# A change to a kernel

A Trainium2 kernel in raw Bass. Each change is traced through the code before it is run; then its result is given, and at the end why.

## The inputs

The reference program's inputs, by name, type and shape:

~~~text
x: float32 [8, 256, 256]
cond_1024: float32 [8, 256]
ctx_1024: float32 [8, 256, 256]
L0_xcond_q_mu: float32 [1, 1, 256]
L0_xcond_q_logsig: float32 [1, 1, 256]
L0_xcond_lnkv_g: float32 [256]
L0_xcond_lnkv_b: float32 [256]
L0_xcond_lnq_g: float32 [256]
L0_xcond_lnq_b: float32 [256]
L0_xcond_lnm_g: float32 [256]
L0_xcond_lnm_b: float32 [256]
L0_xcond_lnp_g: float32 [256]
L0_xcond_lnp_b: float32 [256]
L0_xcond_wk: float32 [256, 256]
L0_xcond_bk: float32 [256]
L0_xcond_wv: float32 [256, 256]
L0_xcond_bv: float32 [256]
L0_xcond_wq: float32 [256, 256]
L0_xcond_bq: float32 [256]
L0_xcond_wu: float32 [256, 256]
L0_xcond_bu: float32 [256]
L0_xcond_w1: float32 [256, 256]
L0_xcond_b1: float32 [256]
L0_xcond_w2: float32 [256, 256]
L0_xcond_b2: float32 [256]
L0_ffn_W_fc: float32 [1024, 256]
L0_ffn_ln_w: float32 [1024]
L0_ffn_ln_b: float32 [1024]
L0_ffn_W_proj: float32 [256, 1024]
~~~

## The kernel

This version passes the check below. Parts that the changes do not touch are left out, as marked.

~~~python
from contextlib import ExitStack
import concourse.bass as bass
from concourse import mybir
F32 = mybir.dt.float32
F16 = mybir.dt.float16
ALU = mybir.AluOpType
ACT = mybir.ActivationFunctionType
AX = mybir.AxisListType
B, N, K, D, H = 8, 256, 256, 256, 1024
ROUNDS = 3
P = 128
C2 = D // P
J2 = N // P
HT = H // P
HALF = 512
LOGIT_SCALE = float(D) ** 0.5
EPS_ATTN = 1e-8
LN_EPS = 1e-5
EPS_TERNARY = 1e-6
STEPS = 2 * B
LEAD = 6
CHUNK = 2 * H * D // P // (ROUNDS - 1) // B
RING = 2
COL = {name: C2 * i for i, name in enumerate(
    ["lnkv_g", "lnkv_b", "lnq_g", "lnm_g", "lnm_b", "bk", "bv", "b1"])}
COL_LNB = C2 * len(COL)
NCOL = COL_LNB + HT
ROW = {name: D * i for i, name in enumerate(["bu", "q_mu", "q_logsig", "lnp_g", "lnp_b", "b2"])}
ROWS_EARLY = 3 * D
ROW_LNW = D * len(ROW)
ROW_COND = ROW_LNW + H
NROW = ROW_COND + B * D
def build(nc, x, ctx_in, w_nat, w_tr, w_fc_t, w_proj_t, cols, rows, out):
    with ExitStack() as stack:
        def sb(name, shape, dt=F32):
            return stack.enter_context(nc.sbuf_tensor(name, [P] + shape, dt))
        def sem(name):
            return stack.enter_context(nc.semaphore(name))
        ps_t = [stack.enter_context(nc.psum_tensor(f"ps_t{i}", [P, HALF], F32)) for i in range(2)]
        ps_mid = [stack.enter_context(nc.psum_tensor(f"ps_mid{i}", [P, HALF], F32)) for i in range(2)]
        ps_low = [stack.enter_context(nc.psum_tensor(f"ps_low{i}", [P, 2, HALF], F32)) for i in range(2)]
        X = sb("X", [B, J2, D])
        S = sb("S", [B, J2, D])
        Y = sb("Y", [B, J2, D])
        XH = sb("XH", [B, J2, D])
        KT = sb("KT", [B, C2, N])
        V = sb("V", [B, J2, D + 2])
        XT = sb("XT", [2, C2, K])
        PR = sb("PR", [4, J2, K])
        GT = sb("GT", [4, C2, K])
        wn = sb("wn", [5, C2, D])
        wt = sb("wt", [3, C2, D])
        Wkq = sb("Wkq", [C2, D])
        Wvu = sb("Wvu", [C2, D])
        wf = sb("wf", [2 * H * D // P])
        w3 = sb("w3", [2 * H * D // P], F16)
        below = sb("below", [CHUNK])
        colv = sb("colv", [NCOL])
        rowv = sb("rowv", [NROW])
        vbias = sb("vbias", [J2, D])
        lnb_out = sb("lnb_out", [J2, D])
        ident = sb("ident", [P])
        ones = sb("ones", [P])
        bcol = sb("bcol", [C2, P])
        lnbh = sb("lnbh", [HT], F16)
        lnbl = sb("lnbl", [HT], F16)
        lnb_row = sb("lnb_row", [D])
        ckv = sb("ckv", [4, 1])
        kgain = sb("kgain", [C2])
        kbias = sb("kbias", [C2])
        b1fold = sb("b1fold", [C2])
        absum = sb("absum", [2])
        thr = sb("thr", [2, 2])
        nmax = sb("nmax", [B, J2])
        rsum = sb("rsum", [B, J2])
        rinv = sb("rinv", [B, J2])
        cinv = sb("cinv", [B, J2, 1])
        mhalf = sb("mhalf", [J2])
        cond_row = rowv[:, ROW_COND:].rearrange("p (b d) -> p b d", b=B)
        def row(name):
            return rowv[:, ROW[name]:ROW[name] + D]
        def col(name, c):
            return colv[:, COL[name] + c:COL[name] + c + 1]
        WK, WV, WU, W1, W2 = range(5)
        TK, TQ, TV = range(3)
# ... lines 86 to 89 left out
        GC = KT[:, :, :, :].rearrange("p b c n -> p (b c n)")[:, 2 * H:4 * H].rearrange("p (r h) -> p r h", r=2)
        XR = PR[:, 0:2]
        vf = V[:, :, :, :].rearrange("p b j d -> p (b j d)")
        def halves(at, n):
            return vf[:, at:at + n // 2].bitcast(F16)
# ... lines 95 to 177 left out
            def __init__(self, name, slots, used, per_item):
                self.slots = slots
                self.used, self.per_item = used, per_item
                self.st = sb(f"{name}_st", [slots, J2, 6])
                self.mv = sb(f"{name}_mv", [slots, J2, 2])
                self.ve = sb(f"{name}_ve", [slots, J2])
                self.nm = sb(f"{name}_nm", [slots, J2])
                self.ab = sb(f"{name}_ab", [slots, 2, J2])
                self.stats_done = sem(f"{name}_stats_done")
                self.moments = sem(f"{name}_moments")
                self.chain = sem(f"{name}_chain")
                self.coef = sem(f"{name}_coef")
# ... lines 190 to 195 left out
        def flat(t, b):
            return t[:, b].rearrange("p j d -> p (j d)")
        def early(n):
            return isinstance(n, int) and n < 2
        def pairs(eng, step, start=0, lo=1, hi=B // 2 - 1):
            for b in range(start, 2 * lo):
                step(b, b % 2, b, None)
            with eng.Fori(lo, hi) as i:
                for u in range(2):
                    step(2 * i + u, u, None, None)
            for b in range(2 * hi, B):
                step(b, b % 2, None, b)
        def in_rounds(eng, step):
            for s in range(LEAD):
                step(0, s, False)
            with eng.Fori(0, ROUNDS - 1) as t:
                for s in range(LEAD, STEPS + LEAD):
                    step(t, s, False)
            for s in range(LEAD, STEPS + LEAD):
                step(ROUNDS - 1, s, True)
        def item(t, s, lag, last):
            i = s - lag
            if i < 0 or (last and i >= STEPS):
                return None
            return t + (i // STEPS), (i // B) % 2, i % B
        def ring(t, half, b):
            return t * STEPS + (B + half * B + b)
        T_FFN = B + ROUNDS * STEPS
        FFN_STEP = STEPS + 1
        def bn_rows(dve, ln, at, tiles):
            dve.sem_inc(dve_held, 1)
            for j in range(J2):
                dve.bn_stats(ln.st[:, at, j], tiles[:, j]).then_inc(ln.stats_done, 1)
        def bn_sum(dve, ln, n, at):
            if ln.slots == 2 and not early(n):
                dve.wait_ge(ln.coef, n - 1)
            dve.wait_ge(ln.stats_done, J2 * n + J2)
            dve.sem_inc(dve_held, 1)
            for j in range(J2):
                dve.bn_aggr(ln.mv[:, at, j], ln.st[:, at, j]).then_inc(ln.moments, 1)
        def ln_coef(pool, ln, n, at, shift=True):
            if ln.slots == 2 and not early(n):
                pool.wait_ge(ln.used, (n - 1) * ln.per_item)
            pool.wait_ge(ln.moments, J2 * n + J2)
            pool.sem_inc(pool_held, 1)
            pool.tensor_scalar(ln.ve[:, at], ln.mv[:, at, :, 1], LN_EPS, None, ALU.add).then_inc(ln.chain, 1)
            if not shift:
                pool.wait_ge(ln.chain, n + 1)
                pool.tensor_tensor(ln.ab[:, at, 0], ln.ve[:, at], mhalf[:], ALU.pow).then_inc(ln.coef, 1)
                return
            pool.tensor_scalar(ln.nm[:, at], ln.mv[:, at, :, 0], -1.0, None, ALU.mult).then_inc(ln.chain, 1)
            pool.wait_ge(ln.chain, n * 3 + 2)
            pool.tensor_tensor(ln.ab[:, at, 0], ln.ve[:, at], mhalf[:], ALU.pow).then_inc(ln.chain, 1)
            pool.wait_ge(ln.chain, n * 3 + 3)
            pool.tensor_tensor(ln.ab[:, at, 1], ln.nm[:, at], ln.ab[:, at, 0], ALU.mult).then_inc(ln.coef, 1)
        def ln_apply(act, ln, n, at, src, dst, ready):
            act.wait_ge(ln.coef, n + 1)
            for j in range(J2):
                last = act.activation(dst[:, j], src[:, j], ACT.Identity,
                                      bias=ln.ab[:, at, 1, j:j + 1], scale=ln.ab[:, at, 0, j:j + 1])
            last.then_inc(ready, 1)
        def centre_gain(dve, ln, n, at, src, dst, gain, done):
            dve.wait_ge(ln.moments, J2 * n + J2)
            for j in range(J2):
                dve.scalar_tensor_tensor(out=dst[:, j], in0=src[:, j], scalar=ln.mv[:, at, j, 0:1], in1=gain,
                                         op0=ALU.subtract, op1=ALU.mult).then_inc(done, 1)
        def rstd_shift(dve, ln, n, at, src, dst, shift, done, ready):
            dve.wait_ge(ln.coef, n + 1)
            dve.wait_ge(done, J2 * n + J2)
            for j in range(J2):
                dve.scalar_tensor_tensor(out=dst[:, j], in0=src[:, j], scalar=ln.ab[:, at, 0, j:j + 1], in1=shift,
                                         op0=ALU.mult, op1=ALU.add).then_inc(ready, 1)
        def blocks_t(pe, dst, src):
            for c in range(C2):
                for j in range(J2):
                    last = pe.transpose(dst[:, c * K + j * P:c * K + (j + 1) * P],
                                        src[:, j, c * P:(c + 1) * P], ident[:])
            last.then_inc(t_ready, 1)
        def product(pe, dst, lhs_t, rhs, n=D):
            for m in range(2):
                for c in range(2):
                    last = pe.matmul(dst(m), lhs_t[:, c, m * P:(m + 1) * P], rhs[:, c, 0:n],
                                     start=(c == 0), stop=(c == 1))
            return last
        def side(ps):
            return lambda m: ps[:, m * D:(m + 1) * D]
        def copy_xt(act, s, u):
            act.wait_ge(t_ready, s + 1)
            act.wait_ge(mid_ready, s + 1)
            act.activation(XT[:, u].rearrange("p c k -> p (c k)"), ps_t[u][:], ACT.Copy).then_inc(t_copied, 1)
        FOLD_CK, FOLD_CV, FOLD_KQ, FOLD_K, FOLD_V, FOLD_ALL = 1, 2, 4, 8, 12, 15
        TERN_ALL = (ROUNDS - 1) * B
# ... lines 288 to 306 left out
        def _(pool):
            pool.memset(ident[:], 0.0).then_inc(consts, 1)
            pool.memset(ones[:], 1.0).then_inc(consts, 1)
            pool.memset(mhalf[:], -0.5).then_inc(consts, 1)
            pool.memset(V[:, :, :, D:D + 1], 1.0).then_inc(consts, 1)
            pool.wait_ge(consts, 1)
            pool.affine_select(out=ident[:], in_=ident[:], compare_op=ALU.not_equal, fill=1.0, base=0,
                               pattern=[[-1, P]], channel_multiplier=1).then_inc(consts, 1)
            pool.wait_ge(consts, 5)
            def prologue(b, u, first, last):
                if last is None:
                    ln_coef(pool, lnc, b + 2, u)
                if first is None or first >= 1:
                    ln_coef(pool, lni, b - 1, 1 - u)
                if last is None or last < B - 1:
                    ln_coef(pool, lnx, b + 1, 1 - u, shift=False)
            ln_coef(pool, lnc, 0, 0)
            ln_coef(pool, lnc, 1, 1)
            ln_coef(pool, lnx, 0, 0, shift=False)
            pairs(pool, prologue)
            ln_coef(pool, lni, B - 1, 1)
            def rstd_g(r, rt):
                if not early(r):
                    pool.wait_ge(o_done, r - 1)
                pool.wait_ge(sq_done, 2 * r + 2)
                pool.sem_inc(pool_held, 1)
                pool.tensor_scalar(grstd[:, rt, 0:1], qsum[:, rt, 0:1], qsum[:, rt, 1:2], H * LN_EPS,
                                   ALU.add, ALU.add).then_inc(g_chain, 1)
                pool.wait_ge(g_chain, 2 * r + 1)
                pool.tensor_tensor(grstd[:, rt, 1:2], grstd[:, rt, 0:1], mhalf[:, 0:1], ALU.pow).then_inc(g_chain, 1)
                pool.wait_ge(g_chain, 2 * r + 2)
                pool.sem_inc(pool_held, 1)
                pool.tensor_scalar(grstd[:, rt, 2:3], grstd[:, rt, 1:2], float(H) ** 0.5, None, ALU.mult)\
                    .then_inc(grstd_ready, 1)
            def ffn(b, u, rt, last=None):
                if rt == 0:
                    rstd_g(2 * b - 1, 1)
                else:
                    if last is None:
                        ln_coef(pool, lnf, b + 2, u, shift=False)
                    rstd_g(2 * b, 0)
                    pool.wait_ge(xf_ready, 2 * b + 2)
                    pool.sem_inc(pool_held, 1)
                    pool.tensor_tensor(flat(X, b), flat(X, b), lnb_out[:].rearrange("p j d -> p (j d)"),
                                       ALU.add).then_inc(x1_shifted, 1)
            def into_ffn(s):
                if (b := s - LEAD) < B:
                    for j in range(J2):
                        pool.tensor_tensor(X[:, b, j], X[:, b, j], row("lnp_b"), ALU.add).then_inc(x_shifted, 1)
                if s in (STEPS - 2, STEPS):
                    k = (s - STEPS + 2) // 2
                    ln_coef(pool, lnf, k, k, shift=False)
                if s == FFN_STEP + 1:
                    pool.wait_ge(lnb_copied, 3)
                    ffn(0, 0, 1)
            def rounds(t, s, last):
                if s == 0:
                    pool.wait_ge(rows_in, 16)
                    for b in range(B):
                        pool.tensor_tensor(cond_row[:, b], cond_row[:, b], row("b2"), ALU.add).then_inc(c_ready, 1)
                    pool.wait_ge(c_ready, B)
                if last:
                    into_ffn(s)
                if it := item(t, s, -3, last):
                    r, half, b = it
                    if half == 0 and s + 3 >= STEPS:
                        ln_coef(pool, lnq, (r - 1) * B + b, b)
                if it := item(t, s, 3, last):
                    r, half, b = it
                    ln_coef(pool, lnp if half else lnm, r * B + b, b)
                if it := item(t, s, 4, last):
                    r, half, b = it
                    if half == 0:
                        pool.wait_ge(xm_ready, r * B + (b + 1))
                        for j in range(J2):
                            pool.tensor_tensor(S[:, b, j], S[:, b, j], cond_row[:, b], ALU.add)\
                                .then_inc(s_shifted, 1)
                    else:
                        pool.wait_ge(p_scaled, r * (J2 * B) + (J2 * b + J2))
                        if last:
                            pool.wait_ge(x_shifted, J2 * b + J2)
                            for j in range(J2):
                                pool.tensor_tensor(X[:, b, j], X[:, b, j], XH[:, b, j], ALU.add)\
                                    .then_inc(x1_ready, 1)
                        else:
                            for j in range(J2):
                                pool.tensor_tensor(Y[:, b, j], XH[:, b, j], row("lnp_b"), ALU.add)\
                                    .then_inc(y_ready, 1)
            in_rounds(pool, rounds)
            def both(b, u, first, last):
                ffn(b, u, 0, last)
                ffn(b, u, 1, last)
            pairs(pool, both, start=1)
            rstd_g(2 * B - 1, 1)
        @block.scalar
        def _(act):
            def load(dst, src, s):
                act.dma_start(dst, src).then_inc(s, 16)
            load(wn[:, WK].rearrange("p c d -> p (c d)"), w_nat[0], wkq_in)
            load(colv[:], cols, cols_in)
            load(wt[:, TK:TQ + 1].rearrange("p w c d -> p w (c d)"), w_tr[0:2].rearrange("w p n -> p w n"), wkq_in)
            load(wn[:, WV:WU + 1].rearrange("p w c d -> p w (c d)"), w_nat[1:3].rearrange("w p n -> p w n"), wvu_in)
            load(wt[:, TV].rearrange("p c d -> p (c d)"), w_tr[2], wvu_in)
            load(rowv[:, 0:ROWS_EARLY], rows[0:ROWS_EARLY].rearrange("(a n) -> a n", a=1)
                 .broadcast_to([P, ROWS_EARLY]), bu_in)
            act.sem_inc(t_copied, RING)
            act.sem_inc(mid_read, 2 * RING)
            ln_apply(act, lnc, 0, 0, S[:, 0], XR[:, 0], xc_ready)
            act.wait_ge(bu_in, 16)
            act.activation(row("q_logsig"), row("q_logsig"), ACT.Exp).then_inc(sig_ready, 1)
            copy_xt(act, 0, 0)
            ln_apply(act, lnc, 1, 1, S[:, 1], XR[:, 1], xc_ready)
            def prologue(b, u, first, last):
                if last is None or last < B - 1:
                    copy_xt(act, b + 1, 1 - u)
                if last is None:
                    ln_apply(act, lnc, b + 2, u, S[:, b + 2], XR[:, u], xc_ready)
                act.wait_ge(w_fold, FOLD_K)
                act.wait_ge(mid_ready, b + (1 + RING))
                for c in range(C2):
                    act.activation(KT[:, b, c], ps_mid[u][:, c * N:(c + 1) * N], ACT.Identity,
                                   bias=kbias[:, c:c + 1], scale=kgain[:, c:c + 1]).then_inc(mid_read, 1)
                if first is None or first >= 1:
                    ln_apply(act, lni, b - 1, 1 - u, Y[:, b - 1], XH[:, b - 1], xq_ready)
            pairs(act, prologue)
            ln_apply(act, lni, B - 1, 1, Y[:, B - 1], XH[:, B - 1], xq_ready)
            def copy_high(b, u):
                act.wait_ge(t_ready, b + (T_FFN + 1))
                if not early(b):
                    act.wait_ge(f1_ready, 4 * b - 4)
                act.activation(XTh[:, u].rearrange("p c k -> p (c k)"), ps_t[0][:], ACT.Copy).then_inc(xth_ready, 1)
            def gelu_half(r, rt, h):
                act.wait_ge(f1_ready, 2 * r + (h + 1))
                if not early(r):
                    act.wait_ge(gc_done, 2 * r - 2)
                act.activation(Gf[:, rt, h * HALF:(h + 1) * HALF], ps_mid[h][:], ACT.Gelu,
                               accum_out=gsum[:, rt, h:h + 1]).then_inc(gelu_done, 1)
            def square_half(r, rt, h):
                act.wait_ge(gneg_ready, r + 1)
                if not early(r):
                    act.wait_ge(grstd_ready, r - 1)
                act.activation(flat(XH, 2 * rt + h), Gf[:, rt, h * HALF:(h + 1) * HALF], ACT.Square, bias=gneg[:, rt:rt + 1],
                               accum_out=qsum[:, rt, h:h + 1]).then_inc(sq_done, 1)
            def high_half(r, rt, h):
                act.wait_ge(tg_ready, 2 * r + (h + 1))
                if not early(r):
                    act.wait_ge(o_ready, r - 1)
                act.activation(GTh[:, rt, 4 * h:4 * h + 4].rearrange("p t k -> p (t k)"), ps_low[rt][:, h],
                               ACT.Copy).then_inc(gth_ready, 1)
            def ffn(b, u, rt, last=None):
                r = 2 * b + rt
                gelu_half(r, rt, 0)
                gelu_half(r, rt, 1)
                if not (isinstance(r, int) and r == 0):
                    high_half(r - 1, 1 - rt, 0)
                    high_half(r - 1, 1 - rt, 1)
                square_half(r, rt, 0)
                square_half(r, rt, 1)
                if rt == 0 and (last is None or last < B - 1):
                    copy_high(b + 1, 1 - u)
            def into_ffn(s):
                if s == STEPS:
                    copy_high(0, 0)
                if s in (FFN_STEP, FFN_STEP + 1):
                    ffn(0, 0, s - FFN_STEP)
            def rounds(t, s, last):
                if it := item(t, s, 0, last):
                    r, half, b = it
                    copy_xt(act, ring(r, half, b), b % 2)
                if s in (1, 2) and isinstance(t, int) and t == 0 and not last:
                    act.wait_ge(ffn_in, 32)
                    raw = wf[:, (s - 1) * C2 * H:s * C2 * H]
                    act.activation(w3[:, (s - 1) * C2 * H:s * C2 * H], raw, ACT.Abs,
                                   accum_out=absum[:, s - 1:s]).then_inc(mag_ready, 1)
                if it := item(t, s, -2, last):
                    r, half, b = it
                    if half == 0 and s + 2 >= STEPS:
                        ln_apply(act, lnq, (r - 1) * B + b, b, Y[:, b], XH[:, b], xq_ready)
                if it := item(t, s, 4, last):
                    r, half, b = it
                    if half == 0:
                        ln_apply(act, lnm, r * B + b, b, S[:, b], XH[:, b], xm_ready)
                    else:
                        ln_apply(act, lnp, r * B + b, b, S[:, b], XH[:, b], xp_ready)
                if it := item(t, s, 1, last):
                    r, half, b = it
                    n = ring(r, half, b)
                    dst = PR if half == 0 else GT
                    if half == 0:
                        act.wait_ge(max_ready, r * B + (b + 1))
                    else:
                        act.wait_ge(mid_ready, n + (1 + RING))
                    if b >= 4:
                        act.wait_ge(low_ready, n - 4 + 1)
                    for j in range(2):
                        src = ps_mid[b % 2][:, j * K:(j + 1) * K]
                        if half == 0:
                            act.activation(dst[:, b % 4, j], src, ACT.Exp, bias=nmax[:, b, j:j + 1],
                                           accum_out=rsum[:, b, j:j + 1]).then_inc(mid_read, 1)
                        else:
                            act.activation(dst[:, b % 4, j], src, ACT.Gelu, bias=b1fold[:, j:j + 1])\
                               .then_inc(mid_read, 1)
                if last:
                    into_ffn(s)
            in_rounds(act, rounds)
            def both(b, u, first, last):
                ffn(b, u, 0, last)
                ffn(b, u, 1, last)
            pairs(act, both, start=1)
            for h in range(2):
                high_half(2 * B - 1, 1, h)
        @block.vector
        def _(dve):
            dve.sem_inc(low_read, 2 * RING)
            def rows_c(b, u):
                dve.wait_ge(ctx_in_sem[u], 8 * b + (16 - 8 * u))
                bn_rows(dve, lnc, u, S[:, b])
            def rows_x(b, u):
                dve.wait_ge(x_in_sem[u], 8 * b + (16 - 8 * u))
                bn_rows(dve, lnx, u, X[:, b])
            def rows_y(b, u):
                dve.wait_ge(y_ready, J2 * b + J2)
                bn_rows(dve, lni, u, Y[:, b])
            rows_c(0, 0)
            bn_sum(dve, lnc, 0, 0)
            dve.wait_ge(cols_in, 16)
            dve.wait_ge(w_prod, 1)
            dve.tensor_tensor(ckv[:, 0:2, 0], ps_low[0][:, 0, 0:2], colv[:, COL["bk"]:COL["bk"] + 2],
                              ALU.add).then_inc(w_fold, 1)
            rows_c(1, 1)
            rows_x(0, 0)
            bn_sum(dve, lnc, 1, 1)
            bn_sum(dve, lnx, 0, 0)
            dve.wait_ge(w_prod, 3)
            dve.tensor_tensor(ckv[:, 2:4, 0], ps_low[0][:, 1, 0:2], colv[:, COL["bv"]:COL["bv"] + 2],
                              ALU.add).then_inc(w_fold, 1)
            for c in range(C2):
# ... lines 544 to 564 left out
            def prologue(b, u, first, last):
# ... lines 566 to 578 left out
                dve.wait_ge(low_ready, b + 1)
                if isinstance(b, int) and b == 0:
                    dve.wait_ge(w_fold, FOLD_V)
                dve.tensor_tensor(V[:, b, :, 0:D], ps_low[u][:, 0].rearrange("p (j d) -> p j d", j=J2), vbias[:],
# ... lines 583 to 596 left out
            def stats_f(b, u):
                dve.wait_ge(x1_ready, J2 * b + J2)
                bn_rows(dve, lnf, u, X[:, b])
                bn_sum(dve, lnf, b, u)
            def apply_f(b, u):
                dve.wait_ge(lnf.coef, b + 1)
                if not early(b):
                    dve.wait_ge(t_ready, b + (T_FFN - 1))
                for j in range(J2):
                    dve.tensor_scalar(XR[:, u, j], X[:, b, j], lnf.mv[:, u, j, 0:1], lnf.ab[:, u, 0, j:j + 1],
                                      ALU.subtract, ALU.mult).then_inc(xf_ready, 1)
            def low_parts(b, u):
                dve.wait_ge(xth_ready, b + 1)
                if not early(b):
                    dve.wait_ge(f1_ready, 4 * b - 4)
                dve.tensor_tensor(XTl[:, u].rearrange("p c k -> p (c k)"), ps_t[0][:],
                                  XTh[:, u].rearrange("p c k -> p (c k)"), ALU.subtract).then_inc(xtl_ready, 1)
            def centre(r, rt):
                dve.wait_ge(gelu_done, 2 * r + 2)
                if not early(r):
                    dve.wait_ge(sq_done, 2 * r - 2)
                dve.tensor_scalar(gneg[:, rt:rt + 1], gsum[:, rt, 0:1], gsum[:, rt, 1:2], -1.0 / H,
                                  ALU.add, ALU.mult).then_inc(gneg_ready, 1)
                if not early(r):
                    dve.wait_ge(tg_ready, 2 * r - 2)
                dve.wait_ge(gneg_ready, r + 1)
                for h in range(2):
                    dve.scalar_tensor_tensor(out=GC[:, rt, h * HALF:(h + 1) * HALF],
                                             in0=Gf[:, rt, h * HALF:(h + 1) * HALF], scalar=gneg[:, rt:rt + 1],
                                             in1=rowv[:, ROW_LNW + h * HALF:ROW_LNW + (h + 1) * HALF],
                                             op0=ALU.add, op1=ALU.mult).then_inc(gc_done, 1)
            def low_half(r, rt, h):
                dve.wait_ge(gth_ready, 2 * r + (h + 1))
                if not early(r):
                    dve.wait_ge(o_ready, r - 1)
                dve.tensor_tensor(GTl[:, rt, 4 * h:4 * h + 4].rearrange("p t k -> p (t k)"), ps_low[rt][:, h],
                                  GTh[:, rt, 4 * h:4 * h + 4].rearrange("p t k -> p (t k)"), ALU.subtract)\
                   .then_inc(gtl_ready, 1)
            def result(b, r, rt):
                dve.wait_ge(o_ready, r + 1)
                dve.wait_ge(grstd_ready, r + 1)
                dve.wait_ge(x1_shifted, b + 1)
                dve.scalar_tensor_tensor(out=X[:, b, rt], in0=ps_t[1][:, 0:D], scalar=grstd[:, rt, 2:3],
                                         in1=X[:, b, rt], op0=ALU.mult, op1=ALU.add).then_inc(o_done, 1)
            def ffn(b, u, rt, last=None):
                r = 2 * b + rt
                first = isinstance(b, int) and b == 0
                if rt == 0 and last is None:
                    stats_f(b + 2, u)
                centre(r, rt)
                if not first:
                    result(b - 1, r - 2, rt)
                if rt == 1 or not first:
                    low_half(r - 1, 1 - rt, 0)
                    low_half(r - 1, 1 - rt, 1)
                if rt == 0 and (last is None or last < B - 1):
                    low_parts(b + 1, 1 - u)
                if rt == 1 and last is None:
                    apply_f(b + 2, u)
            def into_ffn(s):
                if s == STEPS - 4:
                    dve.wait_ge(lnb_prod, 1)
                    dve.tensor_copy(lnb_row[0:1, :], ps_low[0][0:1, 1, 0:D]).then_inc(lnb_copied, 1)
                if s == STEPS - 2:
                    dve.wait_ge(lnb_prod, 2)
                    for j in range(J2):
                        dve.tensor_copy(lnb_out[:, j], ps_low[0][:, 1, D:2 * D]).then_inc(lnb_copied, 1)
                if s in (STEPS - 3, STEPS - 1):
                    k = (s - STEPS + 3) // 2
                    stats_f(k, k)
                if s in (STEPS - 2, STEPS):
                    k = (s - STEPS + 2) // 2
                    apply_f(k, k)
                if s == STEPS:
                    low_parts(0, 0)
                if s in (FFN_STEP, FFN_STEP + 1):
                    ffn(0, 0, s - FFN_STEP)
            def rounds(t, s, last):
                head = isinstance(t, int) and not last
                at_q = item(t, s, -3, last)
                at_q = at_q if at_q and at_q[1] == 0 and s + 3 >= STEPS else None
                if it := item(t, s, 2, last):
                    r, half, b = it
                    if half == 0:
                        dve.wait_ge(mid_read, ring(r, half, b) * 2 + (2 + 2 * RING))
                        dve.reciprocal(rinv[:, b], rsum[:, b]).then_inc(rinv_ready, 1)
                if it := item(t, s, 2, last):
                    r, half, b = it
                    if half == 0:
                        dve.wait_ge(rinv_ready, r * B + (b + 1))
                        for j in range(J2):
                            dve.tensor_scalar(PR[:, b % 4, j], PR[:, b % 4, j], rinv[:, b, j:j + 1], EPS_ATTN,
                                              ALU.mult, ALU.add).then_inc(attn_ready, 1)
                if it := item(t, s, 4, last):
                    r, half, b = it
                    if half == 1:
                        dve.wait_ge(xp_ready, r * B + (b + 1))
                        for j in range(J2):
                            dve.tensor_tensor(XH[:, b, j], XH[:, b, j], row("lnp_g"), ALU.mult)\
                               .then_inc(p_scaled, 1)
                if at_q:
                    r, half, b = at_q
                    dve.wait_ge(y_ready, r * (J2 * B) + (J2 * b + J2))
                    bn_rows(dve, lnq, b, Y[:, b])
                if it := item(t, s, 1, last):
                    r, half, b = it
                    if half == 0:
                        dve.wait_ge(mid_ready, ring(r, half, b) + (1 + RING))
                        dve.tensor_reduce(nmax[:, b], ps_mid[b % 2][:].rearrange("p (j k) -> p j k", j=J2), AX.X,
                                          ALU.max, negate=True).then_inc(max_ready, 1)
                if at_q:
                    r, half, b = at_q
                    bn_sum(dve, lnq, (r - 1) * B + b, b)
                chunk = None
                if not head and not last and s % 2 == 0:
                    k = (s - LEAD) // 2
                    chunk = (t * B + k) * CHUNK
                    cut = bass.ds(chunk, CHUNK)
                if it := item(t, s, 3, last):
                    r, half, b = it
                    n = ring(r, half, b)
                    ps = ps_low[b % 2]
                    dve.wait_ge(low_ready, n + 1)
                    if half == 0:
                        dve.reciprocal(cinv[:, b], ps[:, :, D:D + 1]).then_inc(cinv_ready, 1)
                        if chunk is not None:
                            ternary_below(t * B + k, cut)
                        dve.wait_ge(cinv_ready, r * B + (b + 1))
                        for j in range(J2):
                            dve.scalar_tensor_tensor(out=S[:, b, j], in0=ps[:, j, 0:D], scalar=cinv[:, b, j],
                                                     in1=Y[:, b, j], op0=ALU.mult, op1=ALU.add).then_inc(low_read, 1)
                        ln = lnm
                    else:
                        dve.wait_ge(s_shifted, r * (J2 * B) + (J2 * b + J2))
                        dve.tensor_tensor(flat(S, b), ps[:, 0], flat(S, b), ALU.add).then_inc(low_read, 2)
                        if chunk is not None:
                            ternary_below(t * B + k, cut)
                        ln = lnp
                    dve.wait_ge(low_read, 2 * n + (2 + 2 * RING))
                    bn_rows(dve, ln, b, S[:, b])
                    if chunk is not None:
                        ternary_above(t * B + k, cut, (t * B + k))
                    bn_sum(dve, ln, r * B + b, b)
                if head and s == LEAD - 1:
                    dve.tensor_scalar(thr[:, 0], ps_low[0][:, 1, D + 2:D + 4], 1.0 / (H * D), EPS_TERNARY,
                                      ALU.mult, ALU.add).then_inc(thr_ready, 1)
                    dve.wait_ge(thr_ready, 1)
                    dve.tensor_scalar(thr[:, 1], thr[:, 0], -0.5, None, ALU.mult).then_inc(thr_ready, 1)
                    dve.wait_ge(thr_ready, 2)
                    dve.tensor_scalar(thr[:, 0], thr[:, 1], -1.0, None, ALU.mult).then_inc(thr_ready, 1)
                    dve.wait_ge(thr_ready, 3)
                if last:
                    into_ffn(s)
            def ternary_below(n, cut):
                dve.tensor_scalar(below[:], wf[:, cut], thr_now(1, n), None, ALU.is_lt).then_inc(below_ready, 1)
            def ternary_above(n, cut, done):
                dve.wait_ge(below_ready, n + 1)
                dve.scalar_tensor_tensor(out=w3[:, cut], in0=wf[:, cut], scalar=thr_now(0, n), in1=below[:],
                                         op0=ALU.is_gt, op1=ALU.subtract).then_inc(tern_ready, 1)
            def thr_now(sign, n):
                return thr[:, sign, bass.ds(n_pass[0], 1)]
            n_pass = [None]
            def rounds_with_pass(t, s, last):
                n_pass[0] = t
                rounds(t, s, last)
            in_rounds(dve, rounds_with_pass)
            def both(b, u, first, last):
                ffn(b, u, 0, last)
                ffn(b, u, 1, last)
            pairs(dve, both, start=1)
            result(B - 1, 2 * B - 2, 0)
            for h in range(2):
                low_half(2 * B - 1, 1, h)
            result(B - 1, 2 * B - 1, 1)
        @block.tensor
        def _(pe):
            pe.sem_inc(mid_ready, RING)
            pe.wait_ge(wkq_in, 32)
            pe.wait_ge(cols_in, 16)
            def column(dst, w, v):
                for m in range(C2):
                    for c in range(C2):
                        last = pe.matmul(dst[:, m:m + 1], w[:, c, m * P:(m + 1) * P], v(c),
                                         start=(c == 0), stop=(c == C2 - 1))
                return last
            column(ps_low[0][:, 0], wn[:, WK], lambda c: col("lnkv_b", c)).then_inc(w_prod, 1)
            last = product(pe, side(ps_mid[0]), wt[:, TK], wt[:, TQ])
            pe.wait_ge(wvu_in, 32)
            column(ps_low[0][:, 1], wn[:, WV], lambda c: col("lnkv_b", c)).then_inc(w_prod, 2)
            pe.wait_ge(w_fold, FOLD_CK)
            column(ps_low[1][:, 0], wt[:, TQ], lambda c: ckv[:, c]).then_inc(w_prod, 1)
            product(pe, side(ps_mid[1]), wt[:, TV], wn[:, WU]).then_inc(w_prod, 1)
            pe.wait_ge(cv_spread, 2)
            for c in range(C2):
                last = pe.matmul(ps_low[1][:, 1, 0:D], bcol[:, c], wn[:, WU, c], start=(c == 0), stop=(c == C2 - 1))
            last.then_inc(w_prod, 1)
            pe.wait_ge(consts, 5)
            def context_t(b, u):
                pe.wait_ge(xc_ready, b + 1)
                pe.wait_ge(t_copied, b + 1)
                blocks_t(pe, ps_t[u], XR[:, u])
            def keys_values(b, u):
                pe.wait_ge(t_copied, b + (1 + RING))
                if isinstance(b, int) and b == 0:
                    pe.wait_ge(w_fold, FOLD_V)
                pe.wait_ge(low_read, 2 * b + 2)
                product(pe, side(ps_low[u][:, 0]), XT[:, u], Wvu).then_inc(low_ready, 1)
                pe.wait_ge(mid_read, 2 * b + 2)
                product(pe, side(ps_mid[u]), Wkq, XT[:, u]).then_inc(mid_ready, 1)
            context_t(0, 0)
            def prologue(b, u, first, last):
                if last is None or last < B - 1:
                    context_t(b + 1, 1 - u)
                keys_values(b, u)
# ... lines 811 to 814 left out
            def rows_t(b, u):
                pe.wait_ge(xf_ready, 2 * b + 2)
                if isinstance(b, int) and b == 0:
                    pe.wait_ge(t_copied, T_FFN + RING)
                else:
                    pe.wait_ge(xtl_ready, b)
                blocks_t(pe, ps_t[0], XR[:, u])
            def fc(b, u, r, rt):
                if rt == 0:
                    pe.wait_ge(xtl_ready, b + 1)
                for h in range(2):
                    if isinstance(r, int) and r == 0:
                        pe.wait_ge(mid_read, 2 * T_FFN + 2 * RING)
                    else:
                        pe.wait_ge(gelu_done, 2 * r + (h - 1))
                    parts = [(c, part) for c in range(C2) for part in (XTh, XTl)]
# ... lines 831 to 834 left out
            def hidden_t(r, rt):
                for h in range(2):
                    pe.wait_ge(gc_done, 2 * r + (h + 1))
                    if not early(r):
                        pe.wait_ge(gtl_ready, 2 * r + (h - 3))
                    elif h == 0:
# ... lines 841 to 847 left out
            def proj(r, rt):
                pe.wait_ge(gtl_ready, 2 * r + 2)
                if not (isinstance(r, int) and r == 0):
                    pe.wait_ge(o_done, r)
                for k in range(HT):
                    for part in (GTh, GTl):
                        last = pe.matmul(ps_t[1][:, 0:D], part[:, rt, k], WpT[:, k],
                                         start=(k == 0 and part is GTh), stop=(k == HT - 1 and part is GTl))
                last.then_inc(o_ready, 1)
            def ffn(b, u, rt, last=None):
                r = 2 * b + rt
                first = isinstance(b, int) and b == 0
                fc(b, u, r, rt)
                if rt == 1 or not first:
                    hidden_t(r - 1, 1 - rt)
                if rt == 0 and (last is None or last < B - 1):
                    rows_t(b + 1, 1 - u)
                if not first:
                    proj(r - 2, rt)
            def into_ffn(s):
                if s == STEPS - 4:
                    pe.wait_ge(tern_ready, TERN_ALL)
                    pe.wait_ge(lnb_parts, 2)
                    for k in range(HT):
                        for part in (lnbh, lnbl):
                            last = pe.matmul(ps_low[0][0:1, 1, 0:D], part[:, k:k + 1], WpT[:, k],
                                             start=(k == 0 and part is lnbh), stop=(k == HT - 1 and part is lnbl))
                    last.then_inc(lnb_prod, 1)
                if s == STEPS - 3:
                    pe.wait_ge(lnb_copied, 1)
                    pe.matmul(ps_low[0][:, 1, D:2 * D], ones[0:1, :], lnb_row[0:1, :], start=True, stop=True)\
                      .then_inc(lnb_prod, 1)
                if s == STEPS - 1:
                    rows_t(0, 0)
                if s in (FFN_STEP, FFN_STEP + 1):
                    ffn(0, 0, s - FFN_STEP)
            def rounds(t, s, last):
                if it := item(t, s, 0, last):
                    r, half, b = it
                    if half == 0:
                        pe.wait_ge(xq_ready, r * B + (b + 1))
                    else:
                        pe.wait_ge(xm_ready, r * B + (b + 1))
                    pe.wait_ge(t_copied, ring(r, half, b) + 1)
                    blocks_t(pe, ps_t[b % 2], XH[:, b])
                if it := item(t, s, 1, last):
                    r, half, b = it
                    n = ring(r, half, b)
                    pe.wait_ge(t_copied, n + (1 + RING))
                    pe.wait_ge(mid_read, 2 * n + 2)
                    if half == 0:
                        product(pe, side(ps_mid[b % 2]), KT[:, b], XT[:, b % 2]).then_inc(mid_ready, 1)
                    else:
                        product(pe, side(ps_mid[b % 2]), W1g, XT[:, b % 2]).then_inc(mid_ready, 1)
                if it := item(t, s, 3, last):
                    r, half, b = it
                    n = ring(r, half, b)
                    ps = ps_low[b % 2]
                    if half == 0:
                        pe.wait_ge(attn_ready, r * (J2 * B) + (J2 * b + J2))
                        pe.wait_ge(low_read, 2 * n + 2)
                        if isinstance(t, int) and s == 3 and not last:
                            pe.wait_ge(w_fold, FOLD_ALL)
                        if isinstance(t, int) and s == LEAD - 1 and not last:
                            pe.wait_ge(mag_ready, 2)
                            pe.matmul(ps[:, 1, D + 2:D + 4], ones[:], absum[:], start=True, stop=True)
                        product(pe, lambda m: ps[:, m, 0:D + 1], PR[:, b % 4], V[:, b], D + 1).then_inc(low_ready, 1)
                    else:
                        pe.wait_ge(mid_read, 2 * n + (2 + 2 * RING))
                        pe.wait_ge(low_read, 2 * n + 2)
                        product(pe, side(ps[:, 0]), GT[:, b % 4], wn[:, W2]).then_inc(low_ready, 1)
                if last:
                    into_ffn(s)
            in_rounds(pe, rounds)
            def both(b, u, first, last):
                ffn(b, u, 0, last)
                ffn(b, u, 1, last)
            pairs(pe, both, start=1)
            hidden_t(2 * B - 1, 1)
            proj(2 * B - 2, 0)
            proj(2 * B - 1, 1)
def kernel(**inputs):
    import numpy as np
    import concourse.bacc as bacc
    from concourse.bass_utils import run_bass_kernel_spmd
    g = {k: np.asarray(v) for k, v in inputs.items()}
    xc = {k[len("L0_xcond_"):]: v for k, v in g.items() if k.startswith("L0_xcond_")}
    def tiles(w):
        r, c = w.shape
        return w.reshape(r // P, P, c).transpose(1, 0, 2).reshape(P, -1)
    def columns(v):
        return v.reshape(-1, P).T
    arrays = {
        "x": g["x"],
        "ctx": g["ctx_1024"],
        "w_nat": np.stack([tiles(xc[n]) for n in ("wk", "wv", "wu", "w1", "w2")]),
        "w_tr": np.stack([tiles(xc[n].T) for n in ("wk", "wq", "wv")]),
        "w_fc_t": tiles(g["L0_ffn_W_fc"].T),
        "w_proj_t": tiles(g["L0_ffn_W_proj"].T),
        "cols": np.concatenate([columns(xc[n]) for n in COL] + [columns(g["L0_ffn_ln_b"])], axis=1),
        "rows": np.concatenate([xc[n].reshape(-1) for n in ROW] + [g["L0_ffn_ln_w"], g["cond_1024"].reshape(-1)]),
    }
    arrays = {k: np.ascontiguousarray(v) for k, v in arrays.items()}
    nc = bacc.Bacc("TRN2", target_bir_lowering=False, num_devices=1)
    aps = [nc.dram_tensor(k, v.shape, mybir.dt.from_np(v.dtype), kind="ExternalInput").ap() for k, v in arrays.items()]
    out = nc.dram_tensor("out", g["x"].shape, F32, kind="ExternalOutput").ap()
    build(nc, *aps, out)
    r = run_bass_kernel_spmd(nc, [arrays], core_ids=[0])
    return r.results[0]["out"]
~~~

## The check

Each version is built for the chip and then run in the instruction-level simulator with its race detector on. The run must end, and the outputs must be finite and agree with the reference within bounds. A version can fail by a data race, a semaphore race, a deadlock, NaN or inf, wrong values, a read of memory that it has not written, or a refusal by the build. The simulator fills memory that was never written with NaN and refuses most reads of bytes that still belong to an earlier tile. The race detector takes semaphore waits and drains, with what follows from them, as order. Queue order serves between TensorE's matmuls and transposes, except in the row-tile case below; on another engine it does not order a compute instruction's write after an earlier compute instruction's read, whatever the distance. It also counts as data races, when nothing orders them, two engines on one PSUM bank and 32-partition quadrant, reads included; two matmuls from different row tiles of one tiling mode into one bank and quadrant; and two Pool instructions in which different Q7 cores both read or both write the same 16 partitions, the cores being counted from each operand's start partition. A wait on an engine's compute instruction covers its earlier compute instructions. Most reads of SBUF or PSUM bytes last written under another tensor's name are refused, padding included.

## Change 1, to the kernel above

~~~diff
--- before.py
+++ after.py
@@ -367,9 +367,9 @@
                     pool.wait_ge(c_ready, B)
                 if last:
                     into_ffn(s)
-                if it := item(t, s, -3, last):
-                    r, half, b = it
-                    if half == 0 and s + 3 >= STEPS:
+                if it := item(t, s, -2, last):
+                    r, half, b = it
+                    if half == 0 and s + 2 >= STEPS:
                         ln_coef(pool, lnq, (r - 1) * B + b, b)
                 if it := item(t, s, 3, last):
                     r, half, b = it
@@ -381,7 +381,9 @@
                         for j in range(J2):
                             pool.tensor_tensor(S[:, b, j], S[:, b, j], cond_row[:, b], ALU.add)\
                                 .then_inc(s_shifted, 1)
-                    else:
+                if it := item(t, s, 4 if last else 5, last):
+                    r, half, b = it
+                    if half == 1:
                         pool.wait_ge(p_scaled, r * (J2 * B) + (J2 * b + J2))
                         if last:
                             pool.wait_ge(x_shifted, J2 * b + J2)
@@ -478,9 +480,9 @@
                     raw = wf[:, (s - 1) * C2 * H:s * C2 * H]
                     act.activation(w3[:, (s - 1) * C2 * H:s * C2 * H], raw, ACT.Abs,
                                    accum_out=absum[:, s - 1:s]).then_inc(mag_ready, 1)
-                if it := item(t, s, -2, last):
-                    r, half, b = it
-                    if half == 0 and s + 2 >= STEPS:
+                if it := item(t, s, -1, last):
+                    r, half, b = it
+                    if half == 0 and s + 1 >= STEPS:
                         ln_apply(act, lnq, (r - 1) * B + b, b, Y[:, b], XH[:, b], xq_ready)
                 if it := item(t, s, 4, last):
                     r, half, b = it
@@ -673,8 +675,8 @@
                     ffn(0, 0, s - FFN_STEP)
             def rounds(t, s, last):
                 head = isinstance(t, int) and not last
-                at_q = item(t, s, -3, last)
-                at_q = at_q if at_q and at_q[1] == 0 and s + 3 >= STEPS else None
+                at_q = item(t, s, -2, last)
+                at_q = at_q if at_q and at_q[1] == 0 and s + 2 >= STEPS else None
                 if it := item(t, s, 2, last):
                     r, half, b = it
                     if half == 0:
@@ -687,7 +689,7 @@
                         for j in range(J2):
                             dve.tensor_scalar(PR[:, b % 4, j], PR[:, b % 4, j], rinv[:, b, j:j + 1], EPS_ATTN,
                                               ALU.mult, ALU.add).then_inc(attn_ready, 1)
-                if it := item(t, s, 4, last):
+                if it := item(t, s, 4 if last else 5, last):
                     r, half, b = it
                     if half == 1:
                         dve.wait_ge(xp_ready, r * B + (b + 1))
~~~

### Trace

1. The hunks, in order.
   - Pool, `lnq` coefficients: lag −3 becomes −2, and the guard `s + 3 >= STEPS` becomes `s + 2 >= STEPS`. It touches the `lnq` moments, `chain` and `coef`.
   - Pool, half-1 tail: the `else` at lag 4 becomes a separate item at lag `4 if last else 5`. It touches `XH`, `Y`, `X`, `p_scaled`, `y_ready`, `x_shifted` and `x1_ready`.
   - ACT, `lnq` apply: lag −2 becomes −1, and the guard becomes `s + 1 >= STEPS`. It reads `Y`, writes `XH` and increments `xq_ready`.
   - DVE, `at_q`: lag −3 becomes −2, with its guard. It touches `lnq` statistics of `Y`.
   - DVE, gain by `lnp_g`: lag 4 becomes 5 except in the last round. It touches `XH` and `p_scaled`.

2. The range of `s`. `in_rounds` runs s = 0..5 with t = 0, then `range(LEAD, STEPS + LEAD)`, which is s = 6..21, for t = 0 and t = 1 in the loop, then s = 6..21 for t = 2 as `last`. `item` takes i = s − lag and returns r = t + i // 16, half = (i // 8) % 2, b = i % 8. The head steps s = 0..5 satisfy none of the new guards.

3. Pool `lnq` coefficients at lag −2. The guard starts at s = 14, where i = 16, so r = t + 1, half 0, b = 0. At s = 17, b = 3. At s = 21, i = 23 and b = 7. Eight items per trip are issued, exactly filling the range. In the last round i >= 16 returns `None`. Coefficient counts are therefore 8 per trip, complete.

4. DVE `at_q` at lag −2. The same arithmetic gives b = 0..7 for s = 14..21, and `bn_sum` follows in the same step. Does it find its `Y`? It waits `y_ready >= r * 16 + 2 * b + 2`. Step 5 locates the writer.

5. The half-1 tail at lag 5. Half 1 needs i = 8..15, so s = 13..20 in each loop trip gives b = 0..7, with r = t. At s = 21, i = 16 is half 0 and is skipped. In the last round lag 4 gives s = 12..19. No item straddles the switch, because half 1 of round 1 ends at s = 20 of t = 1. Both DVE and Pool use the same expression, so `p_scaled` and `y_ready` each get 16 increments per loop trip.
   Pool writes `Y[:, b]` at s = 13 + b, and DVE reads it for statistics at s = 14 + b. DVE issues the gain for b at s = 13 + b, behind `xp_ready`, which ACT raises at s = 12 + b. Pool waits for that gain, so the chain runs forward in steps and forms no cycle.

6. Does the later gain collide with the next write of `XH[:, b]`? ACT's `lnq` apply now runs at s = 15 + b. It waits `ln.coef`, which Pool raises after `moments`, which follow DVE's statistics behind `y_ready`. Pool's increment of `y_ready` comes from the instruction that read `XH[:, b, j]`, after `p_scaled`. The order is carried by semaphores throughout, so the write into `XH` is safe.

7. Does `Y` have an earlier reader still pending when Pool rewrites it? The reader is DVE's `scalar_tensor_tensor` with `in1=Y[:, b, j]` at half 0 of the same round, lag 3, which increments `low_read`. DVE waits that `low_read` before `bn_rows`, and `lnm` then leads on through `xm_ready` and half 1 to `p_scaled`. The move makes the write later, not earlier. This closes.

8. ACT `lnq` apply at lag −1. The guard `s + 1 >= STEPS` starts at s = 15: i = 16, b = 0. At s = 18, b = 3. At s = 21, i = 22 and b = 6. The item b = 7 would need i = 23, so s = 22, which the range does not contain. Is it picked up as s = 6 of the next trip? There `item(t, 6, -1)` gives i = 7, half 0, b = 7, r = t, which is the right item, but the guard asks 7 >= 16 and is false. So `ln_apply(act, lnq, ...)` for b = 7 is issued by no step. The old lag −2 covered s = 14..21, exactly eight.

9. What depends on it? PE runs `pe.wait_ge(xq_ready, r * B + (b + 1))` at lag 0, half 0.
   - The printed ACT prologue applies `lni` for b − 1 over the items, then B − 1, which is eight increments of `xq_ready`. Round 0 needs at most 8.
   - During t = 0, ACT adds one at each of s = 15..21: values 9 to 15.
   - PE, t = 0, s = 16..21, r = 1, b = 0..5: it needs 9..14, which ACT supplied one step earlier.
   - PE, t = 1, s = 6, b = 6: needs 15, met.
   - PE, t = 1, s = 7, b = 7: needs 16, while the value is 15.

10. Can anything raise it to 16? The printed `xq_ready` increments in ACT are `lni` in the prologue and `lnq` here. The next `lnq` apply is at t = 1, s = 15. ACT must first pass t = 1, s = 7, where `copy_xt(act, ring(r, half, b), b % 2)` with ring = 16 + 8 + 7 = 31 begins `act.wait_ge(t_ready, s + 1)`, namely 32. That increment belongs to PE's `blocks_t` for the same item, which sits behind `xq_ready >= 16`. ACT waits for PE and PE waits for ACT.

11. Do other engines break the cycle? DVE at t = 1, s = 8 waits `mid_ready` for b = 7, which follows that transpose. Pool waits on moments from DVE. Neither has a printed increment of `xq_ready` or `t_ready`. The cycle stands.

12. Does something fail before t = 1, s = 7? The moved accesses are ordered by steps 5 to 7. `nmax`, `rinv`, the ternary chunks and `lnm` keep their lags. In DVE, `at_q` still lies between the gain and `nmax`, and its statistics wait on a Pool step one earlier. Pool at s = 14 takes the `lnq` coefficient before its lag-5 block; the DVE gain for b = 1 at s = 14 needs only `xp_ready`, so no inversion arises. The left-out `__init__` shows nothing on which this rests. No earlier fault is found, and no operand shape changes.

13. Weighing. The producer-consumer shift itself is sound for Pool and DVE, but ACT's shift drops one of eight items off the end of the static range. The missing increment is certain on every schedule, and the first wait to need it is PE's at round 1, b = 7. A wrong-value result cannot come first, because that wait stops the transpose of stale `XH[:, 7]`. The forecast is a deadlock.

Verdict before the run: it deadlocks (chance of passing: 3 in 100).

### Result

The version deadlocked.

~~~text
DeadlockException: Deadlock detected!
simulate(): machine quiescent with 9 timeline(s) still parked — deadlock:
  Core 0: PE waits for ACT, ACT waits for PE.
  The program has branches, so an instruction said to be still to come may never run.
  Core 0: PE is stuck at I-4145 (EventSemaphore, just before kernel.py:271): xq_ready (Sem119) is 15 and must be >= 16. ACT I-1535 (Activation, kernel.py:254) adds 1 on each pass of its loop, and ACT is stuck in that loop at I-1423; 6 more instructions would add to it.
  Core 0: ACT is stuck at I-1423 (EventSemaphore, just before kernel.py:285): t_ready (Sem128) is 31 and must be >= 32. PE I-4113 (Matmult, kernel.py:271) adds 1 on each pass of its loop, and PE is stuck in that loop at I-4145; 31 more instructions would add to it.
  Core 0: DVE is stuck at I-2631 (TensorReduce, kernel.py:707): mid_ready (Sem130) is 32 and must be >= 33. PE I-4127 (Matmult, kernel.py:277) adds 1 on each pass of its loop, and PE is stuck in that loop at I-4145; 26 more instructions would add to it.
  Core 0: SP is stuck at I-5430 (FusedRegOps, just before kernel.py:304): o_done (Sem160) is 0 and must be >= 2. DVE I-3482 (TensorScalarPtr, kernel.py:641) would add 1, but comes 490 instructions after I-2631, where DVE is stuck; 11 more instructions would add to it.
~~~

## Trying a fix

Step 8 found the fault: ACT's `lnq` apply at lag −1 misses b = 7. PE's `xq_ready` 15 against 16 and ACT's `t_ready` 31 against 32 are steps 9 and 10. A repair must issue eight applies per trip. Lag −2 does; mending the guard would also admit trip t = 0.

~~~diff
--- before.py
+++ after.py
@@ -481,7 +481,7 @@
                     act.activation(w3[:, (s - 1) * C2 * H:s * C2 * H], raw, ACT.Abs,
                                    accum_out=absum[:, s - 1:s]).then_inc(mag_ready, 1)
-                if it := item(t, s, -1, last):
-                    r, half, b = it
-                    if half == 0 and s + 1 >= STEPS:
+                if it := item(t, s, -2, last):
+                    r, half, b = it
+                    if half == 0 and s + 2 >= STEPS:
                         ln_apply(act, lnq, (r - 1) * B + b, b, Y[:, b], XH[:, b], xq_ready)
                 if it := item(t, s, 4, last):
~~~

The apply again runs at s = 14..21, so `xq_ready` gains eight per trip and reaches 16 before PE needs it. The risk is order: statistics, coefficients and apply of one item now share a step. DVE's part needs `y_ready` from Pool's previous step, Pool's `lnq` block comes first in its step, and neither needs ACT's later work of that step, so no cycle forms. The later gain and `Y` writes stay ordered by semaphores. A pass is likely. Chance of passing: 92 in 100.

The patched version passed the check.

The run confirms that, with ACT's `lnq` apply back at lag −2, nothing waits forever and the outputs agree; the patched version was not run on a chip. The patch cures the fault by issuing the missing item. It gives up the ACT hunk, and with it the step between Pool's `lnq` coefficients and the apply, which now share a step. Pool's and DVE's moved lags stay, but no run tested those hunks singly.

## Why change 1 failed

A stage that `in_rounds` runs ahead behind a guard such as `s + 1 >= STEPS`, which bars the next trip from picking an item up at its first steps, must issue its last item within the static range of s. That item is i = `STEPS + B - 1` = 23, and the last step is `STEPS + LEAD - 1` = 21, so the lag may be no later than −2. The original ACT lag stood exactly on that limit; Pool and DVE had a step to spare.

A chip would hang too: the increment is missing from the program itself, and the Trainium skill's page on debugging hangs names unsatisfiable semaphore waits as a cause.

The trace in hindsight. The forecast was right, by the real cause. Step 8 decided it, and steps 9 and 10 hold.

Step 11 misplaces where DVE stops: "DVE at t = 1, s = 8 waits `mid_ready` for b = 7". DVE parks a step earlier, at s = 7 on b = 6, at 30 + 3 = 33, because PE's lag-0 wait precedes its lag-1 product in the same step. The cycle is unaffected.

The patched version keeps the moved Pool and DVE lags and passes, which supports steps 5 to 7 in the simulator. Steps 9 and 10 counted printed increments of `xq_ready` only; the reported value of 15 bears out that the left-out lines had added none.

To carry over. When a software-pipelined stage is moved, recount the items its guard admits over the loop's static range of s. Each item must still be issued exactly once, either within the range of its trip or by a step of a neighbouring trip whose guard admits it.
